# Norm clamp for the query/key l2-norm in the second attention moved from VectorE to GpSimd, with the norm buffer doubled

A Trainium2 kernel in raw Bass, reviewed for correctness before it was run.

## The reference

~~~python
import numpy as np
import jax
import jax.numpy as jnp
def _softmax(x, axis=-1):
    return jax.nn.softmax(x, axis=axis)
def _gelu(x):
    return jax.nn.gelu(x, approximate=True)
def _silu(x):
    return jax.nn.silu(x)
def _sigmoid(x):
    return jax.nn.sigmoid(x)
def _layernorm(x, axis=-1, eps=1e-05):
    m = jnp.mean(x, axis=axis, keepdims=True)
    v = jnp.var(x, axis=axis, keepdims=True)
    return (x - m) / jnp.sqrt(v + eps)
def _scatter_add(tgt, idx, src, axis=0):
    return tgt.at[idx].add(src)
def _segment_sum(src, seg, n):
    return jax.ops.segment_sum(src, seg, n)
kernel_name = 'mk_seq_postln_d1_jaxref_r4_b46bf4'
def setup_inputs(seed: int=0):
    np.random.seed(seed)
    _w = jnp.asarray
    def _L0_attn_setup():
        import jax, jax.numpy as jnp
        import numpy as np
        BATCH, SEQ, D_MODEL = (2, 1024, 256)
        N_HEADS = 16
        HEAD_DIM = D_MODEL // N_HEADS
        WINDOW = 128
        EPS = 1e-05
        def layer_norm(x, g, b):
            m = x.mean(-1, keepdims=True)
            v = ((x - m) ** 2).mean(-1, keepdims=True)
            return (x - m) * jax.lax.rsqrt(v + EPS) * g + b
        def sliding_window_attn(q, k, v, window, scale):
            B, H, S, D = q.shape
            W = window
            C = S // W
            qc = q.reshape(B, H, C, W, D)
            kc = k.reshape(B, H, C, W, D)
            vc = v.reshape(B, H, C, W, D)
            kprev = jnp.pad(kc, ((0, 0), (0, 0), (1, 0), (0, 0), (0, 0)))[:, :, :C]
            vprev = jnp.pad(vc, ((0, 0), (0, 0), (1, 0), (0, 0), (0, 0)))[:, :, :C]
            kcat = jnp.concatenate([kprev, kc], axis=3)
            vcat = jnp.concatenate([vprev, vc], axis=3)
            scores = jnp.einsum('bhcqd,bhckd->bhcqk', qc, kcat) * scale
            i = jnp.arange(W)[:, None]
            j = jnp.arange(2 * W)[None, :]
            band = (j >= i + 1) & (j <= i + W)
            cidx = jnp.arange(C)[:, None, None]
            valid = band[None] & ((cidx > 0) | (j[None] >= W))
            scores = jnp.where(valid[None, None], scores, -jnp.inf)
            attn = jax.nn.softmax(scores, axis=-1)
            out = jnp.einsum('bhcqk,bhckd->bhcqd', attn, vcat)
            return out.reshape(B, H, S, D)
        key = jax.random.key(seed)
        ks = jax.random.split(key, 8)
        s = 0.02
        d = D_MODEL
        return {'x': jax.random.normal(ks[0], (BATCH, SEQ, d), dtype=jnp.float32), 'w_qkv': jax.random.normal(ks[1], (3 * d, d), dtype=jnp.float32) * s, 'w_o': jax.random.normal(ks[2], (d, d), dtype=jnp.float32) * s, 'ln1_g': jnp.ones((d,), jnp.float32), 'ln1_b': jnp.zeros((d,), jnp.float32), 'ln2_g': jnp.ones((d,), jnp.float32), 'ln2_b': jnp.zeros((d,), jnp.float32), 'mlp_w1': jax.random.normal(ks[3], (4 * d, d), dtype=jnp.float32) * s, 'mlp_b1': jnp.zeros((4 * d,), jnp.float32), 'mlp_w2': jax.random.normal(ks[4], (d, 4 * d), dtype=jnp.float32) * s, 'mlp_b2': jnp.zeros((d,), jnp.float32)}
    _L0_attn_in = _L0_attn_setup()
    def _L0_ffn_setup():
        import jax, jax.numpy as jnp
        import numpy as np
        DIM = 256
        DEPTH = 2
        HEADS = 8
        DIM_HEAD = 64
        WINDOW = 128
        INNER = HEADS * DIM_HEAD
        HID = int(DIM * 4 * 2 / 3)
        B, N = (2, 2048)
        QK_SCALE = 8.0
        def shift_token(t):
            t1, t2 = jnp.split(t, 2, axis=-1)
            t2 = jnp.pad(t2, ((0, 0), (1, 0), (0, 0)))[:, :-1]
            return jnp.concatenate([t1, t2], axis=-1)
        def l2norm(t):
            return t / jnp.clip(jnp.linalg.norm(t, axis=-1, keepdims=True), 1e-12)
        def rotate_half(x):
            x1, x2 = jnp.split(x, 2, axis=-1)
            return jnp.concatenate([-x2, x1], axis=-1)
        def rotary_xpos(q, k):
            n = q.shape[-2]
            half_idx = jnp.arange(0, DIM_HEAD, 2, dtype=jnp.float32)
            inv_freq = 1.0 / 10000.0 ** (half_idx / DIM_HEAD)
            t = jnp.arange(n, dtype=jnp.float32)
            freqs = t[:, None] * inv_freq[None, :]
            freqs = jnp.concatenate([freqs, freqs], axis=-1)
            base = (half_idx + 0.4 * DIM_HEAD) / (1.4 * DIM_HEAD)
            power = (t - n // 2) / float(WINDOW // 2)
            scale = base[None, :] ** power[:, None]
            scale = jnp.concatenate([scale, scale], axis=-1)
            cos, sin = (jnp.cos(freqs), jnp.sin(freqs))
            q = q * cos * scale + rotate_half(q) * sin * scale
            k = k * cos / scale + rotate_half(k) * sin / scale
            return (q, k)
        def local_attention(q, k, v):
            b, h, n, d = q.shape
            w = n // WINDOW
            bq = q.reshape(b, h, w, WINDOW, d) * QK_SCALE
            bk = k.reshape(b, h, w, WINDOW, d)
            bv = v.reshape(b, h, w, WINDOW, d)
            def look_around(t):
                p = jnp.pad(t, ((0, 0), (0, 0), (1, 0), (0, 0), (0, 0)))
                return jnp.concatenate([p[:, :, :w], p[:, :, 1:]], axis=3)
            bk, bv = (look_around(bk), look_around(bv))
            bt = jnp.arange(n).reshape(w, WINDOW)
            btp = jnp.pad(bt, ((1, 0), (0, 0)), constant_values=-1)
            btk = jnp.concatenate([btp[:w], btp[1:]], axis=1)
            sim = jnp.einsum('bhwid,bhwjd->bhwij', bq, bk)
            i = bt[:, :, None]
            j = btk[:, None, :]
            mask = (i < j) | (i > j + WINDOW) | (j == -1)
            sim = jnp.where(mask, -jnp.finfo(sim.dtype).max, sim)
            attn = jax.nn.softmax(sim, axis=-1)
            out = jnp.einsum('bhwij,bhwjd->bhwid', attn, bv)
            return out.reshape(b, h, n, d)
        def _layer(x, wqkv, qs, ksc, wo, lg, lb, w1, b1, w2, b2):
            b, n, _ = x.shape
            h = shift_token(x)
            qkv = h @ wqkv
            q, k, v = jnp.split(qkv, 3, axis=-1)
            to_heads = lambda t: t.reshape(b, n, HEADS, DIM_HEAD).transpose(0, 2, 1, 3)
            q, k, v = (to_heads(q), to_heads(k), to_heads(v))
            q = l2norm(q) * qs
            k = l2norm(k) * ksc
            q, k = rotary_xpos(q, k)
            o = local_attention(q, k, v)
            o = o.transpose(0, 2, 1, 3).reshape(b, n, INNER)
            x = x + o @ wo
            h = shift_token(x)
            mu = h.mean(-1, keepdims=True)
            var = h.var(-1, keepdims=True)
            h = (h - mu) / jnp.sqrt(var + 1e-05) * lg + lb
            h = h @ w1 + b1
            a, g = jnp.split(h, 2, axis=-1)
            h = a * jax.nn.gelu(g, approximate=False)
            x = x + h @ w2 + b2
            return x
        key = jax.random.key(seed)
        ks = jax.random.split(key, 6)
        return {'x': jax.random.normal(ks[0], (B, N, DIM), jnp.float32), 'wqkv': jax.random.normal(ks[1], (DEPTH, DIM, 3 * INNER), jnp.float32) * 0.02, 'q_scale': jnp.ones((DEPTH, DIM_HEAD), jnp.float32), 'k_scale': jnp.ones((DEPTH, DIM_HEAD), jnp.float32), 'wo': jax.random.normal(ks[2], (DEPTH, INNER, DIM), jnp.float32) * 0.02, 'ln_g': jnp.ones((DEPTH, DIM), jnp.float32), 'ln_b': jnp.zeros((DEPTH, DIM), jnp.float32), 'w1': jax.random.normal(ks[3], (DEPTH, DIM, 2 * HID), jnp.float32) * 0.02, 'b1': jnp.zeros((DEPTH, 2 * HID), jnp.float32), 'w2': jax.random.normal(ks[4], (DEPTH, HID, DIM), jnp.float32) * 0.02, 'b2': jnp.zeros((DEPTH, DIM), jnp.float32)}
    _L0_ffn_in = _L0_ffn_setup()
    _d = {'L0_attn_x': _L0_attn_in['x'], 'L0_attn_w_qkv': _L0_attn_in['w_qkv'], 'L0_attn_w_o': _L0_attn_in['w_o'], 'L0_attn_ln1_g': _L0_attn_in['ln1_g'], 'L0_attn_ln1_b': _L0_attn_in['ln1_b'], 'L0_attn_ln2_g': _L0_attn_in['ln2_g'], 'L0_attn_ln2_b': _L0_attn_in['ln2_b'], 'L0_attn_mlp_w1': _L0_attn_in['mlp_w1'], 'L0_attn_mlp_b1': _L0_attn_in['mlp_b1'], 'L0_attn_mlp_w2': _L0_attn_in['mlp_w2'], 'L0_attn_mlp_b2': _L0_attn_in['mlp_b2'], 'L0_ffn_wqkv': _L0_ffn_in['wqkv'], 'L0_ffn_q_scale': _L0_ffn_in['q_scale'], 'L0_ffn_k_scale': _L0_ffn_in['k_scale'], 'L0_ffn_wo': _L0_ffn_in['wo'], 'L0_ffn_ln_g': _L0_ffn_in['ln_g'], 'L0_ffn_ln_b': _L0_ffn_in['ln_b'], 'L0_ffn_w1': _L0_ffn_in['w1'], 'L0_ffn_b1': _L0_ffn_in['b1'], 'L0_ffn_w2': _L0_ffn_in['w2'], 'L0_ffn_b2': _L0_ffn_in['b2']}
    _x0 = _d['L0_attn_x']
    _d['L0_attn_x'] = jax.random.normal(jax.random.fold_in(jax.random.key(seed), 1), (2, 2048, 256), dtype=_x0.dtype)
    del _x0
    return _d
def reference(L0_attn_x, L0_attn_w_qkv, L0_attn_w_o, L0_attn_ln1_g, L0_attn_ln1_b, L0_attn_ln2_g, L0_attn_ln2_b, L0_attn_mlp_w1, L0_attn_mlp_b1, L0_attn_mlp_w2, L0_attn_mlp_b2, L0_ffn_wqkv, L0_ffn_q_scale, L0_ffn_k_scale, L0_ffn_wo, L0_ffn_ln_g, L0_ffn_ln_b, L0_ffn_w1, L0_ffn_b1, L0_ffn_w2, L0_ffn_b2):
    def _L0_attn_ref(x, w_qkv, w_o, ln1_g, ln1_b, ln2_g, ln2_b, mlp_w1, mlp_b1, mlp_w2, mlp_b2):
        import jax, jax.numpy as jnp
        import numpy as np
        BATCH, SEQ, D_MODEL = (2, 1024, 256)
        N_HEADS = 16
        HEAD_DIM = D_MODEL // N_HEADS
        WINDOW = 128
        EPS = 1e-05
        def layer_norm(x, g, b):
            m = x.mean(-1, keepdims=True)
            v = ((x - m) ** 2).mean(-1, keepdims=True)
            return (x - m) * jax.lax.rsqrt(v + EPS) * g + b
        def sliding_window_attn(q, k, v, window, scale):
            B, H, S, D = q.shape
            W = window
            C = S // W
            qc = q.reshape(B, H, C, W, D)
            kc = k.reshape(B, H, C, W, D)
            vc = v.reshape(B, H, C, W, D)
            kprev = jnp.pad(kc, ((0, 0), (0, 0), (1, 0), (0, 0), (0, 0)))[:, :, :C]
            vprev = jnp.pad(vc, ((0, 0), (0, 0), (1, 0), (0, 0), (0, 0)))[:, :, :C]
            kcat = jnp.concatenate([kprev, kc], axis=3)
            vcat = jnp.concatenate([vprev, vc], axis=3)
            scores = jnp.einsum('bhcqd,bhckd->bhcqk', qc, kcat) * scale
            i = jnp.arange(W)[:, None]
            j = jnp.arange(2 * W)[None, :]
            band = (j >= i + 1) & (j <= i + W)
            cidx = jnp.arange(C)[:, None, None]
            valid = band[None] & ((cidx > 0) | (j[None] >= W))
            scores = jnp.where(valid[None, None], scores, -jnp.inf)
            attn = jax.nn.softmax(scores, axis=-1)
            out = jnp.einsum('bhcqk,bhckd->bhcqd', attn, vcat)
            return out.reshape(B, H, S, D)
        B, S, D = x.shape
        H, hd = (N_HEADS, HEAD_DIM)
        scale = 1.0 / np.sqrt(hd).astype(np.float32)
        h = layer_norm(x, ln1_g, ln1_b)
        qkv = (h @ w_qkv.T).reshape(B, S, 3, H, hd)
        q = jnp.transpose(qkv[:, :, 0], (0, 2, 1, 3))
        k = jnp.transpose(qkv[:, :, 1], (0, 2, 1, 3))
        v = jnp.transpose(qkv[:, :, 2], (0, 2, 1, 3))
        attn = sliding_window_attn(q, k, v, WINDOW, scale)
        attn = jnp.transpose(attn, (0, 2, 1, 3)).reshape(B, S, D)
        x = x + attn @ w_o.T
        h = layer_norm(x, ln2_g, ln2_b)
        h = jax.nn.gelu(h @ mlp_w1.T + mlp_b1, approximate=False)
        return x + h @ mlp_w2.T + mlp_b2
    def _L0_ffn_ref(x, wqkv, q_scale, k_scale, wo, ln_g, ln_b, w1, b1, w2, b2):
        import jax, jax.numpy as jnp
        import numpy as np
        DIM = 256
        DEPTH = 2
        HEADS = 8
        DIM_HEAD = 64
        WINDOW = 128
        INNER = HEADS * DIM_HEAD
        HID = int(DIM * 4 * 2 / 3)
        B, N = (2, 2048)
        QK_SCALE = 8.0
        def shift_token(t):
            t1, t2 = jnp.split(t, 2, axis=-1)
            t2 = jnp.pad(t2, ((0, 0), (1, 0), (0, 0)))[:, :-1]
            return jnp.concatenate([t1, t2], axis=-1)
        def l2norm(t):
            return t / jnp.clip(jnp.linalg.norm(t, axis=-1, keepdims=True), 1e-12)
        def rotate_half(x):
            x1, x2 = jnp.split(x, 2, axis=-1)
            return jnp.concatenate([-x2, x1], axis=-1)
        def rotary_xpos(q, k):
            n = q.shape[-2]
            half_idx = jnp.arange(0, DIM_HEAD, 2, dtype=jnp.float32)
            inv_freq = 1.0 / 10000.0 ** (half_idx / DIM_HEAD)
            t = jnp.arange(n, dtype=jnp.float32)
            freqs = t[:, None] * inv_freq[None, :]
            freqs = jnp.concatenate([freqs, freqs], axis=-1)
            base = (half_idx + 0.4 * DIM_HEAD) / (1.4 * DIM_HEAD)
            power = (t - n // 2) / float(WINDOW // 2)
            scale = base[None, :] ** power[:, None]
            scale = jnp.concatenate([scale, scale], axis=-1)
            cos, sin = (jnp.cos(freqs), jnp.sin(freqs))
            q = q * cos * scale + rotate_half(q) * sin * scale
            k = k * cos / scale + rotate_half(k) * sin / scale
            return (q, k)
        def local_attention(q, k, v):
            b, h, n, d = q.shape
            w = n // WINDOW
            bq = q.reshape(b, h, w, WINDOW, d) * QK_SCALE
            bk = k.reshape(b, h, w, WINDOW, d)
            bv = v.reshape(b, h, w, WINDOW, d)
            def look_around(t):
                p = jnp.pad(t, ((0, 0), (0, 0), (1, 0), (0, 0), (0, 0)))
                return jnp.concatenate([p[:, :, :w], p[:, :, 1:]], axis=3)
            bk, bv = (look_around(bk), look_around(bv))
            bt = jnp.arange(n).reshape(w, WINDOW)
            btp = jnp.pad(bt, ((1, 0), (0, 0)), constant_values=-1)
            btk = jnp.concatenate([btp[:w], btp[1:]], axis=1)
            sim = jnp.einsum('bhwid,bhwjd->bhwij', bq, bk)
            i = bt[:, :, None]
            j = btk[:, None, :]
            mask = (i < j) | (i > j + WINDOW) | (j == -1)
            sim = jnp.where(mask, -jnp.finfo(sim.dtype).max, sim)
            attn = jax.nn.softmax(sim, axis=-1)
            out = jnp.einsum('bhwij,bhwjd->bhwid', attn, bv)
            return out.reshape(b, h, n, d)
        def _layer(x, wqkv, qs, ksc, wo, lg, lb, w1, b1, w2, b2):
            b, n, _ = x.shape
            h = shift_token(x)
            qkv = h @ wqkv
            q, k, v = jnp.split(qkv, 3, axis=-1)
            to_heads = lambda t: t.reshape(b, n, HEADS, DIM_HEAD).transpose(0, 2, 1, 3)
            q, k, v = (to_heads(q), to_heads(k), to_heads(v))
            q = l2norm(q) * qs
            k = l2norm(k) * ksc
            q, k = rotary_xpos(q, k)
            o = local_attention(q, k, v)
            o = o.transpose(0, 2, 1, 3).reshape(b, n, INNER)
            x = x + o @ wo
            h = shift_token(x)
            mu = h.mean(-1, keepdims=True)
            var = h.var(-1, keepdims=True)
            h = (h - mu) / jnp.sqrt(var + 1e-05) * lg + lb
            h = h @ w1 + b1
            a, g = jnp.split(h, 2, axis=-1)
            h = a * jax.nn.gelu(g, approximate=False)
            x = x + h @ w2 + b2
            return x
        for l in range(DEPTH):
            x = _layer(x, wqkv[l], q_scale[l], k_scale[l], wo[l], ln_g[l], ln_b[l], w1[l], b1[l], w2[l], b2[l])
        return x
    x = L0_attn_x
    x = _layernorm(x + _L0_attn_ref(x, L0_attn_w_qkv, L0_attn_w_o, L0_attn_ln1_g, L0_attn_ln1_b, L0_attn_ln2_g, L0_attn_ln2_b, L0_attn_mlp_w1, L0_attn_mlp_b1, L0_attn_mlp_w2, L0_attn_mlp_b2), axis=-1)
    x = _layernorm(x + _L0_ffn_ref(x, L0_ffn_wqkv, L0_ffn_q_scale, L0_ffn_k_scale, L0_ffn_wo, L0_ffn_ln_g, L0_ffn_ln_b, L0_ffn_w1, L0_ffn_b1, L0_ffn_w2, L0_ffn_b2), axis=-1)
    return x
_drawn_inputs = setup_inputs
def setup_inputs(seed=0):
    import zlib
    import numpy as np
    out = dict(_drawn_inputs(seed))
    spreads = {'L0_attn_ln1_g': (1.0, 0.6),
     'L0_attn_ln1_b': (0.0, 0.8),
     'L0_attn_ln2_g': (1.0, 0.6),
     'L0_attn_ln2_b': (0.0, 2.0),
     'L0_attn_mlp_b1': (0.0, 1.427),
     'L0_attn_mlp_b2': (0.0, 0.561),
     'L0_ffn_q_scale': (1.0, 0.6),
     'L0_ffn_k_scale': (1.0, 0.6),
     'L0_ffn_ln_g': (1.0, 0.6),
     'L0_ffn_ln_b': (0.0, 0.8),
     'L0_ffn_b1': (0.0, 0.8),
     'L0_ffn_b2': (0.0, 0.1)}
    factors = {'L0_attn_w_qkv': 7.77,
     'L0_attn_w_o': 7.586,
     'L0_ffn_wqkv': 3.442,
     'L0_ffn_wo': 3.396,
     'L0_attn_mlp_w1': 2.894}
    for name, (base, spread) in spreads.items():
        noise = np.random.default_rng([zlib.crc32(name.encode()), seed]).standard_normal(out[name].shape)
        drawn = base * np.exp(spread * noise) if base else spread * noise
        out[name] = jnp.asarray(drawn.astype(out[name].dtype))
    for name, factor in factors.items():
        out[name] = (out[name] * factor).astype(out[name].dtype)
    return out
~~~

## The kernel before

This version passed the check below.

Parts that the change does not touch are left out, as marked.

~~~python
from contextlib import ExitStack
import concourse.bass as bass
import numpy as np
from concourse import mybir
F32 = mybir.dt.float32
F32R = mybir.dt.float32r
I32 = mybir.dt.int32
ALU = mybir.AluOpType
ACT = mybir.ActivationFunctionType
AX = mybir.AxisListType
P = 128
B, SEQ, D = 2, 2048, 256
TOK = B * SEQ
NCH = TOK // P
U = 4
ITERS = NCH // U
KD = D // P
GT = 4 * P
NGRP = TOK // GT
LAYERS = 2
EPS = 1e-5
RING = 4
SPLIT = 8
VRING = 4
MASKED = -1.0e30
BIG = 3.0e38
class Attention:
    def __init__(self, heads, dim, rows, row_step):
        self.NH, self.DH = heads, dim
        self.NP = heads // 2
        self.R = rows
        self.RS = row_step
        self.HPT = P // row_step
        self.NT = heads // self.HPT
        self.OC = heads * dim
        self.KO = self.OC // P
        self.QKV = 3 * self.OC
# ... lines 38 to 41 left out
ATT_A = Attention(heads=16, dim=16, rows=32, row_step=32)
ATT_B = Attention(heads=8, dim=64, rows=64, row_step=64)
# ... lines 44 to 56 left out
MLP_A = Mlp(4 * D, False, (0, 4, 5, 6, 7, 3), (1, 2), (0, 1), 4)
MLP_B = Mlp(int(D * 4 * 2 / 3), True, (0, 2, 6, 7, 1, 3), (4, 5), (0, 2), 2)
WA = max(ATT_A.WCOLS, ATT_B.WCOLS)
WM = max(MLP_A.WCOLS, MLP_B.WCOLS)
A_FIRST, A_LAST = -4, NCH + 2
# ... lines 62 to 69 left out
A_PIECES = (0, 1, 3, 4, 2, 5, 6, 7)
# ... lines 71 to 78 left out
B_FIRST, B_LAST = -3, NCH + 2
# ... lines 80 to 85 left out
def b_projected(n, part):
    return [(1, 2, 5), (3, 4, 6)][n][part] if n < 2 else 3 * n + (2, 1, 3)[part]
def b_steps():
    return range(B_FIRST, B_LAST)
def build(nc, io):
    x_state = nc.dram_tensor("x_state", ((LAYERS + 1) * TOK, D), F32, kind="Internal").ap()
    x_state_sh = nc.dram_tensor("x_state_sh", ((LAYERS + 1) * (TOK + P), P), F32, kind="Internal").ap()
    x_mid = nc.dram_tensor("x_mid", (TOK, D), F32, kind="Internal").ap()
    x_mid_sh = nc.dram_tensor("x_mid_sh", (TOK + P, P), F32, kind="Internal").ap()
    inverse_rows = nc.dram_tensor("inverse_rows", (2 * 32, P), F32, kind="Internal").ap()
    ctx = ExitStack()
    with ctx:
        def sbuf(name, shape, dt=F32, at=ctx):
            return at.enter_context(nc.sbuf_tensor(name, shape, dt))
        def sem(name):
            return ctx.enter_context(nc.semaphore(name))
        psum = ctx.enter_context(nc.psum_tensor("psum", [P, 8, 512], F32))
        bank = [psum[:, i, :] for i in range(8)]
        work = bank[0:3]
        scores = bank[3:5]
        probs_t = bank[5:7]
        heads_out = bank[7]
        w_raw = sbuf("w_raw", [P, max(WA, WM)])
        wa_hi, wa_lo = sbuf("wa_hi", [P, WA], F32R), sbuf("wa_lo", [P, WA], F32R)
        wm_hi, wm_lo = sbuf("wm_hi", [P, WM], F32R), sbuf("wm_lo", [P, WM], F32R)
        ident = sbuf("ident", [P, P])
        zero_row = sbuf("zero_row", [P, 2, P])
        minus_half = sbuf("minus_half", [P, 16])
        b_inv = sbuf("b_inv", [P, 32])
        b_inv_turned = sbuf("b_inv_turned", [P, 32])
        vec_a = sbuf("vec_a", [P, 16])
        vec_b = sbuf("vec_b", [P, 16])
        row_b2 = sbuf("row_b2", [P, D])
        g_in = [sbuf(f"g_in{i}", [P, 4, 3, P]) for i in range(2)]
        g_z = sbuf("g_z", [P, 4, D])
        warm = sbuf("warm", [P, 1])
        f_stats = sbuf("f_stats", [P, 4, 6])
        f_mv = sbuf("f_mv", [P, 4, 2])
        f_ve = sbuf("f_ve", [P, 4])
        f_rstd = sbuf("f_rstd", [P, 4])
        g_stats = sbuf("g_stats", [P, 4, 6])
        g_mv = sbuf("g_mv", [P, 4, 2])
        g_ve = sbuf("g_ve", [P, 4])
        g_rstd = sbuf("g_rstd", [P, 4])
        g_h32 = sbuf("g_h32", [P, KD, GT])
        g_h_hi, g_h_lo = sbuf("g_h_hi", [P, KD, GT], F32R), sbuf("g_h_lo", [P, KD, GT], F32R)
        y_out = sbuf("y_out", [P, 2, D])
        x_in = sbuf("x_in", [P, U, 2, P])
        x_res = sbuf("x_res", [P, 2, D])
        b_h_hi, b_h_lo = sbuf("b_h_hi", [P, 2, D], F32R), sbuf("b_h_lo", [P, 2, D], F32R)
        h_hi, h_lo = b_h_hi[:, 0, :], b_h_lo[:, 0, :]
        a_o_hi, a_o_lo = b_h_hi[:, 1, :], b_h_lo[:, 1, :]
        mask = sbuf("mask", [P, 2 * P])
        mask0 = sbuf("mask0", [P, 2 * P])
        rope_in = sbuf("rope_in", [P, U, D])
        rope_scale = sbuf("rope_scale", [P, 4, 64])
        head_t, a_o = rope_in[:, 2:4, :].rearrange("p a d -> p (a d)"), mask[:]
        b_ctx = ExitStack()
        v_tok = [sbuf(f"v_tok{i}", [P, 512], at=b_ctx) for i in range(U)]
        masked = sbuf("masked", [P, 2, 4, 2, P], at=b_ctx)
        b_probs = sbuf("b_probs", [P, 2, 4, 2, P], at=b_ctx)
        b_pt = sbuf("b_pt", [P, 2, 4, 2, P], at=b_ctx)
        neg_max = sbuf("neg_max", [P, 2, 4], at=b_ctx)
        row_sum = sbuf("row_sum", [P, 2, 8], at=b_ctx)
        b_o = sbuf("b_o", [P, 512], at=b_ctx)
        b_o_hi = sbuf("b_o_hi", [P, 512], F32R, b_ctx)
        sbuf("b_gap", [P, 16], at=b_ctx)
        b_inv_t = sbuf("b_inv_t", [P, 2, 4, P], at=b_ctx)
        b_o_lo = sbuf("b_o_lo", [P, 512], F32R, b_ctx)
        qk = [g_h32, g_z[:].rearrange("p (a c) d -> p a (c d)", a=2)]
        q_t_hi, q_t_lo = [sbuf(f"q_t_{h}", [P, 4, P], F32R, b_ctx) for h in ("hi", "lo")]
        k_t_hi, k_t_lo = [sbuf(f"k_t_{h}", [P, 4, 3, P], F32R, b_ctx) for h in ("hi", "lo")]
        sbuf("b_space", [P, 1544], at=b_ctx)
        squares = [sbuf("q_sq", [P, 2, 512], at=b_ctx), sbuf("k_sq", [P, 2, 512], at=b_ctx)]
        g_in_flat = [t[:].rearrange("p c a d -> p (c a d)") for t in g_in]
        cos_part = [g_in_flat[0][:, 512 * i:512 * i + 512] for i in range(2)]
        rope = g_in_flat[0][:, 1024:1280].rearrange("p (a d) -> p a d", a=4)
        norm2, norm2c, rnorm = [g_in_flat[0][:, 1280 + 16 * i:1296 + 16 * i] for i in range(3)]
        rot = [g_in_flat[1][:, 512 * i:512 * i + 512] for i in range(2)]
        b_ctx.close()
        a_ctx = ExitStack()
        z = sbuf("z", [P, D], at=a_ctx)
        h32 = sbuf("h32", [P, D], at=a_ctx)
        stats = sbuf("stats", [P, 6], at=a_ctx)
        mean_var = sbuf("mean_var", [P, 2], at=a_ctx)
        var_eps = sbuf("var_eps", [P, 1], at=a_ctx)
        rstd = sbuf("rstd", [P, 1], at=a_ctx)
        q_twice = sbuf("q_twice", [P, 16, 2, 16], at=a_ctx)
        k_twice = sbuf("k_twice", [P, 16, 2, 16], at=a_ctx)
        q_rounded = sbuf("q_rounded", [P, 4, P], F32R, a_ctx)
        q_t = sbuf("q_t", [P, 4, 2, P], F32R, a_ctx)
        k_t = [sbuf(f"k_t_{h}", [P, 4, 3, P], F32R, a_ctx) for h in ("high", "low")]
        row_kind = sbuf("row_kind", [P, 2], at=a_ctx)
        sbuf("a_space", [P, 1534], at=a_ctx)
        v_aug = sbuf("v_aug", [P, VRING, 16, 32], at=a_ctx)
        a_probs = sbuf("a_probs", [P, 2, 4, P], at=a_ctx)
        a_neg_max = sbuf("a_neg_max", [P, 2, 4, 4], at=a_ctx)
        p_now, p_before = [sbuf(n, [P, 4, 4, P], at=a_ctx) for n in ("p_now", "p_before")]
        not_yet = sbuf("not_yet", [P, P], at=a_ctx)
        big = sbuf("big", [P, 1], at=a_ctx)
        wm_raw = sbuf("wm_raw", [P, MLP_A.WCOLS], at=a_ctx)
        a_inv = sbuf("a_inv", [P, 16], at=a_ctx)
        a_ctx.close()
        m_ctx = ExitStack()
        gate = [sbuf(f"gate{i}", [P, GT], at=m_ctx) for i in range(RING)]
        hid = [sbuf(f"hid{i}", [P, GT], at=m_ctx) for i in range(RING)]
        u_hi = sbuf("u_hi", [P, 8, GT], F32R, m_ctx)
        sbuf("m_space", [P, 40], at=m_ctx)
        g_fin = sbuf("g_fin", [P, 4, D], at=m_ctx)
        g_sum = [None, sbuf("g_sum1", [P, 4, D], at=m_ctx)]
        u_lo = sbuf("u_lo", [P, 8, GT], F32R, m_ctx)
        g_old = [None, sbuf("g_old1", [P, 4, D], at=m_ctx)]
        g_new = sbuf("g_new", [P, 4, D], at=m_ctx)
        g_old[0] = sbuf("g_old0", [P, 4, D], at=m_ctx)
        g_sum[0] = sbuf("g_sum0", [P, 4, D], at=m_ctx)
        m_ctx.close()
        consts_loaded = sem("consts_loaded")
        consts_set = sem("consts_set")
        first_zero_stored = sem("first_zero_stored")
        zero_rows_stored = sem("zero_rows_stored")
        wa_loaded, wm_loaded = sem("wa_loaded"), sem("wm_loaded")
        wa_split, wm_split = sem("wa_split"), sem("wm_split")
        wa_hi_done, wm_hi_done = sem("wa_hi_done"), sem("wm_hi_done")
        def sems(prefix, names):
            return {n: sem(f"{prefix}_{n}") for n in names.split()}
        SA = sems("a", """load0 load1 load2 load3 res0 res1 store0 store1 params phase_set
            ln_step ln_rstd z_ready xt_ready h32_ready h_hi h_lo
            projected v_copied qk_twice stack_t kt_hi kt_lo qt_rounded qt_ready
            scores_ready max_ready exp_ready pt_ready pt_copied select_ready pv_done head_copied
            out_steps o_ready o_hi o_lo y_ready""")
        SB = sems("b", """load0 load1 load2 load3 res0 res1 store0 store1 params
            xt_ready h_hi h_lo projected v_copied q_squared k_squared norm2_part norm2_ready rnorm_ready
            rope_ready q_parts k_parts q_rot k_rot qk_t kt_hi qt_hi kt_copied qt_copied
            scores_ready max_ready exp_ready pt_ready pt_act pt_dve pv_done
            inv_ready inv_turned inv_stored inv_spread0 inv_spread1 o_scaled o_hi o_lo wo_ready y_ready""")
        mlp_names = """load0 load1 old0 old1 store out_store params stats aggr var rstd z_ready xt_ready h32_ready h_hi h_lo h_lo_pool
            in_ready gate_ready hid_ready u_hi u_lo_dve u_lo_pool y_ready y_added res_ready
            f_sum f_stats f_var f_rstd fin_ready"""
        MA = sems("ma", " ".join(n for n in mlp_names.split() if n not in ("hid_ready", "u_lo_pool", "out_store")))
        MB = sems("mb", mlp_names)
        def mlp_behind(layer):
            return (MLP_A, MA) if layer == 0 else (MLP_B, MB)
        def next_layer(layer):
            return 0 if layer is None else layer + 1
        block = ctx.enter_context(nc.Block())
        def load_attention_weights(sp, which, splits):
            if splits is not None:
                sp.wait_ge(wm_split, splits * SPLIT)
            sp.dma_start(w_raw[:, 0:which.shape[-1]], which).then_inc(wa_loaded, 16)
        def load_mlp_weights(sp, which, splits):
            sp.wait_ge(wa_split, splits * SPLIT)
            sp.dma_start(w_raw[:, 0:which.shape[-1]], which).then_inc(wm_loaded, 16)
        def sp_attention_a(sp):
            S = SA
            def load(n):
# ... lines 241 to 823 left out
        B_LOWS = [("u_lo_dve", 1), ("u_lo_pool", 1), ("u_lo_dve", 2), ("u_lo_pool", 2), ("u_lo_pool", 3), ("u_lo_dve", 3)]
# ... lines 825 to 931 left out
        def dve_attention_a(v):
            c, S = ATT_A, SA
            W0, W1, W2 = bank[0], bank[1], bank[2]
            picks = not_yet[:].bitcast(I32).unsqueeze(1).to_broadcast([P, 4, P])
            def heads(ap):
                return ap.rearrange("p (h d) -> p h d", d=c.DH)
            def x_of(m):
# ... lines 939 to 977 left out
            def maxima(i):
                n, r = a_round(i)
                s = psum[:, 4 + 2 * (i % 2):6 + 2 * (i % 2), :].rearrange("p b (j a k) -> p (b j) a k", j=2, a=2)
                now = a_keys(n)[1]
                if i == 0:
                    v.wait_ge(S["params"], 32)
                    v.wait_ge(consts_set, 1)
                v.wait_ge(S["scores_ready"], i + 1)
                data = big[:].unsqueeze(2).to_broadcast([P, 4, P]) if a_batch_first(n) else s[:, :, 1 - now, :]
                nc.vector.copy_predicated(s[:, :, now, :], picks, data).then_inc(S["max_ready"], 1)
                v.wait_ge(S["max_ready"], 2 * i + 1)
                nc.vector.tensor_reduce(a_neg_max[:, n % 2, r, :], s[:, :, now, :], AX.X, ALU.min).then_inc(S["max_ready"], 1)
            def normalize_heads(n):
                v.wait_ge(S["out_steps"], a_out_step(n, 0))
                src = bank[a_heads_bank(n)].rearrange("p (h d) -> p h d", d=32)
                nc.vector.reciprocal(a_inv[:], src[:, :, 16]).then_inc(S["o_ready"], 1)
                v.wait_ge(S["o_ready"], 2 * n + 1)
                nc.vector.tensor_tensor(heads(a_o), src[:, :, 0:16], a_inv[:].unsqueeze(2).to_broadcast([P, 16, 16]),
                                        ALU.mult).then_inc(S["o_ready"], 1)
            def split_o(n):
                v.wait_ge(S["o_hi"], n + 1)
                nc.vector.tensor_tensor(a_o_lo, bank[a_heads_bank(n)][:, D:2 * D], a_o_hi.bitcast(F32), ALU.subtract).then_inc(S["o_lo"], 1)
            def add_residual(n):
                v.wait_ge(S["out_steps"], a_out_step(n, 2))
                v.wait_ge(S[f"res{n % 2}"], 16 * (n // 2 + 1))
                v.wait_ge(S[f"store{n % 2}"], 16 + 16 * (n // 2))
                nc.vector.tensor_tensor(y_out[:, n % 2, :], a_out(n)[:, 0:D], x_res[:, n % 2, :], ALU.add).then_inc(S["y_ready"], 1)
            for s in a_steps():
                if s == NCH:
                    add_residual(NCH - 3)
                if a_chunk(s - 2) and s != NCH + 1:
                    normalize_heads(s - 2)
                if a_chunk(s):
                    maxima(4 * s)
                    maxima(4 * s + 1)
                if a_chunk(s + 2):
                    gain_bias(s + 2)
                if s + 2 == 0:
                    for k, i in enumerate(A_PIECES):
                        if k == 4:
                            layer_norm_stats(1)
                        split_low(v, nc.vector, w_raw, wa_lo, wa_hi, wa_hi_done, wa_split, c.WCOLS, i, 0, k)
                if a_chunk(s - 2) and s != NCH - 1:
                    split_o(s - 2)
                if s == NCH - 1:
                    dve_mlp(v, MLP_A, MA, None, opening=2)
                if a_chunk(s + 3):
                    normalize(s + 3)
                if s == NCH - 2:
                    dve_mlp(v, MLP_A, MA, None, opening=1)
                if a_chunk(s + 4) and s + 4 != 1:
                    layer_norm_stats(s + 4)
                if s == NCH - 3:
                    dve_mlp(v, MLP_A, MA, None, opening=0)
                if a_chunk(s):
                    maxima(4 * s + 2)
                    maxima(4 * s + 3)
                if s == NCH - 1:
                    dve_mlp(v, MLP_A, MA, None, opening=3)
                    split_o(NCH - 3)
                elif s == NCH:
                    normalize_heads(NCH - 1)
                    add_residual(NCH - 2)
                elif a_chunk(s - 2):
                    add_residual(s - 2)
                if a_chunk(s + 1):
                    finish_q_t(s + 1)
                    low_k_t(s + 1)
        def dve_attention(v, layer, opening=False):
            c, S, g0 = ATT_B, SB, layer * NCH
            W0, W1, W2, O = bank[0], bank[2], bank[1], bank[3]
            def heads(ap):
                return ap.rearrange("p (h d) -> p h d", d=c.DH)
            def h_low(n):
                v.wait_ge(S["h_hi"], g0 + n + 1)
                nc.vector.tensor_tensor(b_h_lo[:, n % 2, :], W2[:, 0:D], b_h_hi[:, n % 2, :].bitcast(F32),
                                        ALU.subtract).then_inc(S["h_lo"], 1)
            def norms(n, i):
                v.wait_ge(S[["q_squared", "k_squared"][i]], g0 + n + 1)
                nc.vector.tensor_reduce(norm2[:, 8 * i:8 * i + 8], heads(squares[i][:, n % 2, :]), AX.X,
                                        ALU.add).then_inc(S["norm2_part"], 1)
                if i == 0:
                    v.wait_ge(S["norm2_part"], 2 * (g0 + n) + 2)
                    if g0 + n > 0:
                        v.wait_ge(S["rnorm_ready"], g0 + n)
                    nc.vector.tensor_scalar_max(norm2c[:], norm2[:], 1e-24).then_inc(S["norm2_ready"], 1)
            def rotate_q(n):
                v.wait_ge(S["rope_ready"], g0 + n + 1)
                rotate(nc.vector, 0, n, S["q_parts"])
                v.wait_ge(S["q_parts"], 4 * (g0 + n) + 3)
                nc.vector.tensor_tensor(cos_part[0][:], cos_part[0][:], squares[0][:, n % 2, :], ALU.add).then_inc(S["q_parts"], 1)
            def rotate_first_k():
                if g0 > 0:
                    v.wait_ge(S["k_rot"], g0)
                v.wait_ge(S["norm2_part"], 2 * g0 + 1)
                rotate(nc.vector, 1, 0, S["k_parts"])
                v.wait_ge(S["k_parts"], 4 * g0 + 3)
                nc.vector.tensor_tensor(cos_part[1][:], cos_part[1][:], squares[1][:, 0, :], ALU.add).then_inc(S["k_parts"], 1)
            def scale_rotated(n):
                v.wait_ge(S["rnorm_ready"], g0 + n + 1)
                if g0 + n > 0:
                    v.wait_ge(S["qk_t"], 2 * (g0 + n))
                for i, summed, done in ((0, "q_parts", "q_rot"), (1, "k_parts", "k_rot")):
                    v.wait_ge(S[summed], 4 * (g0 + n) + 4)
                    r = rnorm[:, 8 * i:8 * i + 8].unsqueeze(2).to_broadcast([P, c.NH, c.DH])
                    nc.vector.tensor_tensor(heads(rot[i][:]), heads(cos_part[i][:]), r, ALU.mult).then_inc(S[done], 1)
            def k_t_low(n):
                v.wait_ge(S["kt_hi"], g0 + n + 1)
                nc.vector.tensor_tensor(k_t_lo[:, :, n % 3, :], W1[:].rearrange("p (t q) -> p t q", q=P),
                                        k_t_hi[:, :, n % 3, :].bitcast(F32), ALU.subtract).then_inc(S["kt_copied"], 1)
            def q_t_low(n):
                v.wait_ge(S["qt_hi"], g0 + n + 1)
                nc.vector.tensor_tensor(q_t_lo[:], W0[:].rearrange("p (t q) -> p t q", q=P), q_t_hi[:].bitcast(F32),
                                        ALU.subtract).then_inc(S["qt_copied"], 1)
            def maxima(n, r):
                i = 2 * (g0 + n) + r
                if n + r == 0:
                    v.wait_ge(S["params"], 64 + 16 * layer)
                v.wait_ge(S["scores_ready"], i + 1)
                if i >= 2:
                    v.wait_ge(S["exp_ready"], i - 1)
                now = a_keys(n)[1]
                at = slice(now * P, now * P + P) if b_batch_first(n) else slice(0, 2 * P)
                for k in range(4):
                    out = masked[:, r, k, :, :].rearrange("p a q -> p (a q)")
                    src = bank[4 + 2 * r + k % 2][:, (k // 2) * 256:(k // 2) * 256 + 256]
                    ins = nc.vector.tensor_tensor_reduce(out[:, at], src[:, at], (mask if now else mask0)[:, at], -1.0, BIG,
                                                         ALU.add, ALU.min, neg_max[:, r, k:k + 1])
                ins.then_inc(S["max_ready"], 1)
            def copy_probs(n, r):
                i = 2 * (g0 + n) + r
                v.wait_ge(S["pt_ready"], i + 1)
                if i >= 2:
                    v.wait_ge(S["pv_done"], i - 1)
                b_copy_probs(nc.vector.tensor_copy, n, r, 1).then_inc(S["pt_dve"], 1)
            def invert_sums(n):
                v.wait_ge(S["exp_ready"], 2 * (g0 + n) + 2)
                nc.vector.reciprocal(b_inv[:, 0:c.NH], row_sum[:, n % 2, :]).then_inc(S["inv_ready"], 1)
                v.wait_ge(S["inv_ready"], g0 + n + 1)
                if g0 + n > 0:
                    v.wait_ge(S["inv_stored"], 16 * (g0 + n))
                nc.vector.transpose(b_inv_turned[:], b_inv[:]).then_inc(S["inv_turned"], 1)
            def scale_o(n):
                v.wait_ge(S[f"inv_spread{n % 2}"], 32 * ((g0 + n) // 2) + 32)
                v.wait_ge(S["pv_done"], 2 * (g0 + n) + 2)
                if n == 0:
                    v.wait_ge(zero_rows_stored, layer * 32 + 16)
                if g0 + n > 0:
                    v.wait_ge(S["o_lo"], g0 + n)
                nc.vector.tensor_tensor(b_o[:].rearrange("p (t q) -> p t q", q=P), O[:].rearrange("p (t q) -> p t q", q=P),
                                        b_inv_t[:, n % 2, :, :], ALU.mult).then_inc(S["o_scaled"], 1)
            def add_residual(n):
                v.wait_ge(S["wo_ready"], g0 + n + 1)
                v.wait_ge(S[f"res{n % 2}"], 16 * ((g0 + n) // 2 + 1))
                v.wait_ge(S[f"store{n % 2}"], 32 + 32 * ((g0 + n) // 2))
                nc.vector.tensor_tensor(y_out[:, n % 2, :], bank[b_out(n)][:, 0:D], x_res[:, n % 2, :], ALU.add).then_inc(S["y_ready"], 1)
            if opening == 1:
                v.wait_ge(S["h_hi"], g0 + 2)
                nc.vector.tensor_tensor(b_h_lo[:].rearrange("p n d -> p (n d)"), bank[mlp_behind(layer)[0].Z[0]][:],
                                        b_h_hi[:].rearrange("p n d -> p (n d)").bitcast(F32), ALU.subtract).then_inc(S["h_lo"], 2)
                return
            if opening == 2:
                norms(0, 1)
# ... lines 1141 to 1209 left out
        def rotate(engine, i, n, done):
# ... lines 1211 to 1214 left out
            engine.tensor_tensor(cos_part[i][:].rearrange("p (h d) -> p h d", d=64), x, table(2 * i, 0, 64),
                                 ALU.mult).then_inc(done, 1)
            s = squares[i][:, n % 2, :].rearrange("p (h d) -> p h d", d=64)
            engine.tensor_tensor(s[:, :, 0:half], x[:, :, half:64], table(2 * i + 1, 0, half), ALU.mult).then_inc(done, 1)
            engine.tensor_tensor(s[:, :, half:64], x[:, :, 0:half], table(2 * i + 1, half, 64), ALU.mult).then_inc(done, 1)
# ... lines 1220 to 1500 left out
        def act_attention(a, layer, opening=False):
# ... lines 1502 to 1508 left out
            def copy_qk(n, i):
# ... lines 1510 to 1514 left out
                nc.scalar.activation(qk[i][:, n % 2, :], src[:], ACT.Copy)
                nc.scalar.activation(squares[i][:, n % 2, :], src[:], ACT.Square).then_inc(S[squared], 1)
            def copy_v(n):
                a.wait_ge(S["projected"], 3 * g0 + b_projected(n, 2))
# ... lines 1519 to 1653 left out
        def _(a):
            act_attention_a(a)
            act_mlp(a, MLP_A, MA, None)
            for layer in range(LAYERS):
                act_attention(a, layer)
                act_mlp(a, MLP_B, MB, layer)
        def pool_attention_a(pool):
            S = SA
            def inverse_std(m):
                pool.wait_ge(S["ln_step"], 3 * m + 3)
                if m > 0:
                    pool.wait_ge(S["z_ready"], m)
                nc.gpsimd.tensor_tensor(rstd[:], var_eps[:], minus_half[:, 0:1], ALU.pow).then_inc(S["ln_rstd"], 1)
            def h_high(m):
                pool.wait_ge(S["h32_ready"], m + 1)
                pool.wait_ge(S["projected"], 2 * m)
                nc.gpsimd.tensor_copy(h_hi, h32[:]).then_inc(S["h_hi"], 1)
            def h_low(m):
                pool.wait_ge(S["h_hi"], m + 1)
                nc.gpsimd.tensor_tensor(h_lo, h32[:], h_hi.bitcast(F32), ALU.subtract).then_inc(S["h_lo"], 1)
            def select(i):
                r = i % 4
                pool.wait_ge(S["pt_copied"], i + 1)
                now, before = p_now[:, r, :, :], p_before[:, r, :, :]
                if not a_batch_first(i // 4):
                    nc.gpsimd.affine_select(before, now, [[0, 4], [-1, P]], ALU.is_ge, 0.0, base=-1, channel_multiplier=1)
                nc.gpsimd.affine_select(now, now, [[0, 4], [1, P]], ALU.is_ge, 0.0, base=0, channel_multiplier=-1).then_inc(
                    S["select_ready"], 1)
            nc.gpsimd.memset(v_aug[:].rearrange("p n h d -> p (n h d)"), 1.0).then_inc(S["phase_set"], 1)
            pool.wait_ge(consts_set, 1)
            for s in a_steps():
                if s == -2:
                    h_low(0)
                    inverse_std(1)
                if s == 0:
                    h_low(1)
                if a_chunk(s - 1):
                    select(4 * s - 2)
                    select(4 * s - 1)
                if 5 <= s < 5 + SPLIT:
                    split_low(pool, nc.gpsimd, wm_raw, wm_lo, wm_hi, wm_hi_done, wm_split, MLP_A.WCOLS, s - 5, 0)
                if a_chunk(s):
                    select(4 * s)
                if a_chunk(s):
                    select(4 * s + 1)
                if s == NCH - 1:
                    pool_mlp(pool, MLP_A, MA, None, opening=1)
                if a_chunk(s + 4) and s + 4 != 1:
                    inverse_std(s + 4)
                if a_chunk(s + 2) and s >= 0:
                    h_high(s + 2)
                    h_low(s + 2)
                if s == NCH - 3:
                    pool_mlp(pool, MLP_A, MA, None, opening=0)
            pool.wait_ge(S["y_ready"], NCH)
        def pool_attention(pool, layer, opening=False):
            S, g0 = SB, layer * NCH
            def tables(n):
                pool.wait_ge(S[f"load{n % U}"], b_load_count(layer, n))
                if n == 0:
                    pool.wait_ge(S["params"], 64 + 16 * layer)
                if g0 + n > 0:
                    pool.wait_ge(S["q_parts"], 4 * (g0 + n))
                    pool.wait_ge(S["k_parts"], 4 * (g0 + n))
                nc.gpsimd.tensor_tensor(rope[:].rearrange("p a d -> p (a d)"), rope_in[:, n % U, :],
                                        rope_scale[:].rearrange("p a d -> p (a d)"), ALU.mult).then_inc(S["rope_ready"], 1)
            def rotate_k(n):
                if g0 + n > 0:
                    pool.wait_ge(S["k_rot"], g0 + n)
                pool.wait_ge(S["rope_ready"], g0 + n + 1)
                pool.wait_ge(S["norm2_part"], 2 * (g0 + n) + 1)
                rotate(nc.gpsimd, 1, n, S["k_parts"])
                pool.wait_ge(S["k_parts"], 4 * (g0 + n) + 3)
                nc.gpsimd.tensor_tensor(cos_part[1][:], cos_part[1][:], squares[1][:, n % 2, :], ALU.add).then_inc(S["k_parts"], 1)
            def inverse_norms(n):
                if g0 + n > 0:
                    pool.wait_ge(S["k_rot"], g0 + n)
                pool.wait_ge(S["norm2_ready"], g0 + n + 1)
                nc.gpsimd.tensor_tensor(rnorm[:], norm2c[:], minus_half[:], ALU.pow).then_inc(S["rnorm_ready"], 1)
            def o_low(n):
                pool.wait_ge(S["o_hi"], g0 + n + 1)
                nc.gpsimd.tensor_tensor(b_o_lo[:], b_o[:], b_o_hi[:].bitcast(F32), ALU.subtract).then_inc(S["o_lo"], 1)
            if opening:
                for n in range(2):
                    tables(n)
                    if n == 1:
                        rotate_k(n)
                    inverse_norms(n)
                return
            for s in b_steps():
                if s == 0:
                    pool_mlp(pool, *mlp_behind(layer), None if layer == 0 else layer - 1, opening="finish")
                if b_chunk(s - 2):
                    o_low(s - 2)
                if s == NCH - 1:
                    pool_mlp(pool, MLP_B, MB, layer, opening=0)
                if s == NCH:
                    pool_mlp(pool, MLP_B, MB, layer, opening=1)
                if 5 <= s < 5 + 2 * SPLIT and s % 2 == 1:
                    split_low(pool, nc.gpsimd, w_raw, wm_lo, wm_hi, wm_hi_done, wm_split, MLP_B.WCOLS, (s - 5) // 2, layer + 1)
                if b_chunk(s + 1) and s + 1 > 1:
                    inverse_norms(s + 1)
                if b_chunk(s + 2) and s + 2 > 1:
                    tables(s + 2)
                if b_chunk(s + 2) and s + 2 > 1:
                    rotate_k(s + 2)
            pool.wait_ge(S["y_ready"], g0 + NCH)
        def pool_mlp(pool, c, S, layer, opening=None):
            def inverse_std(t):
                pool.wait_ge(S["var"], t + 1)
                nc.gpsimd.tensor_tensor(g_rstd[:], g_ve[:], minus_half[:, 0:4], ALU.pow).then_inc(S["rstd"], 1)
            def h_low(t):
                pool.wait_ge(S["h_hi"], t + 1)
                nc.gpsimd.tensor_tensor(g_h_lo[:, 0, :], g_h32[:, 0, :], g_h_hi[:, 0, :].bitcast(F32),
                                        ALU.subtract).then_inc(S["h_lo_pool"], 1)
            def residual(t, slot, steady):
                pool.wait_ge(S[f"load{slot}"], m_load_count(c, t, slot))
                if steady:
                    pool.wait_ge(S["fin_ready"], t - 1)
                src = g_in[slot][:, :, 0:2, :] if c is MLP_A else g_in[slot][:, :, 0:3:2, :]
                for i in range(2):
                    half = slice(i * P, i * P + P)
                    ins = nc.gpsimd.tensor_tensor(g_sum[slot][:, :, half], src[:, :, i, :],
                                                  row_b2[:, half].unsqueeze(1).to_broadcast([P, 4, P]), ALU.add)
                ins.then_inc(S["res_ready"], 1)
            def low(t, f):
                pool.wait_ge(S["u_hi"], t * c.NF + (f + 1))
                nc.gpsimd.tensor_tensor(u_lo[:, f, :], hid[f % RING][:], u_hi[:, f, :].bitcast(F32),
                                        ALU.subtract).then_inc(S["u_lo_pool"], 1)
            def inverse_std_behind(t, at=slice(0, 4), more=0):
                pool.wait_ge(S["f_var"], t + 1 + more)
                nc.gpsimd.tensor_tensor(f_rstd[:, at], f_ve[:, at], minus_half[:, at], ALU.pow).then_inc(S["f_rstd"], 1)
            def group(t, slot, more, before, steady, pieces):
                overlap = not more and next_layer(layer) < LAYERS
                if c.gated and pieces:
                    pool.wait_ge(S["f_sum"], t)
                for i in pieces:
                    split_low(pool, nc.gpsimd, w_raw, wa_lo, wa_hi, wa_hi_done, wa_split, ATT_B.WCOLS, i,
                              1 if layer is None else layer + 2)
                if more:
                    inverse_std(t + 1)
                if c.gated:
                    low(t, 1)
                if overlap:
                    inverse_std_behind(t - 1)
                if c.gated:
                    low(t, 3)
                    low(t, 4)
                elif more:
                    pool.wait_ge(S["z_ready"], t + 2)
                residual(t, slot, steady)
                if more:
                    h_low(t + 1)
                if before and not overlap:
                    inverse_std_behind(t - 1)
# ... lines 1809 to 1822 left out
            if next_layer(layer) >= LAYERS:
                inverse_std_behind(base + (NGRP - 1), slice(0, 2))
                inverse_std_behind(base + (NGRP - 1), slice(2, 4), 1)
        @block.gpsimd
        def _(pool):
            pool_attention_a(pool)
# ... lines 1829 to 1866 left out
def rope_tables():
# ... lines 1868 to 1879 left out
    return np.tile(np.concatenate(parts, 1).astype(np.float32), (B, 1))
def kernel(L0_attn_x, L0_attn_w_qkv, L0_attn_w_o, L0_attn_ln1_g, L0_attn_ln1_b, L0_attn_ln2_g, L0_attn_ln2_b,
# ... lines 1882 to 1893 left out
    H = MLP_B.H
# ... lines 1895 to 1918 left out
    for name, arr in data.items():
        arrays[f"in_{name}"] = np.ascontiguousarray(arr)
        io[name] = nc.dram_tensor(f"in_{name}", arrays[f"in_{name}"].shape, F32, kind="ExternalInput").ap()
    io["out"] = nc.dram_tensor("out_x", (TOK, D), F32, kind="ExternalOutput").ap()
# ... lines 1923 to 1926 left out
~~~

## The change

The sums of squares for q and k are still reduced on VectorE, but the clamp against 1e-24 now runs on GpSimd, directly before the power that turns it into the inverse norm. This takes one small instruction and two waits off VectorE's critical stream. `norm2` becomes two 16-column buffers selected by chunk parity, so VectorE can reduce the next chunk while GpSimd still reads the current one. `norm2c` and `rnorm` move up by 16 columns in the same scratch space inside `g_in[0]`.

~~~diff
--- before.py
+++ after.py
@@ -159,9 +159,10 @@
         squares = [sbuf("q_sq", [P, 2, 512], at=b_ctx), sbuf("k_sq", [P, 2, 512], at=b_ctx)]
         g_in_flat = [t[:].rearrange("p c a d -> p (c a d)") for t in g_in]
         cos_part = [g_in_flat[0][:, 512 * i:512 * i + 512] for i in range(2)]
         rope = g_in_flat[0][:, 1024:1280].rearrange("p (a d) -> p a d", a=4)
-        norm2, norm2c, rnorm = [g_in_flat[0][:, 1280 + 16 * i:1296 + 16 * i] for i in range(3)]
+        norm2 = [g_in_flat[0][:, 1280 + 16 * i:1296 + 16 * i] for i in range(2)]
+        norm2c, rnorm = [g_in_flat[0][:, 1312 + 16 * i:1328 + 16 * i] for i in range(2)]
         rot = [g_in_flat[1][:, 512 * i:512 * i + 512] for i in range(2)]
         b_ctx.close()
         a_ctx = ExitStack()
         z = sbuf("z", [P, D], at=a_ctx)
@@ -1053,15 +1054,12 @@
                 nc.vector.tensor_tensor(b_h_lo[:, n % 2, :], W2[:, 0:D], b_h_hi[:, n % 2, :].bitcast(F32),
                                         ALU.subtract).then_inc(S["h_lo"], 1)
             def norms(n, i):
                 v.wait_ge(S[["q_squared", "k_squared"][i]], g0 + n + 1)
-                nc.vector.tensor_reduce(norm2[:, 8 * i:8 * i + 8], heads(squares[i][:, n % 2, :]), AX.X,
+                if g0 + n > 1:
+                    v.wait_ge(S["rnorm_ready"], g0 + n - 1)
+                nc.vector.tensor_reduce(norm2[n % 2][:, 8 * i:8 * i + 8], heads(squares[i][:, n % 2, :]), AX.X,
                                         ALU.add).then_inc(S["norm2_part"], 1)
-                if i == 0:
-                    v.wait_ge(S["norm2_part"], 2 * (g0 + n) + 2)
-                    if g0 + n > 0:
-                        v.wait_ge(S["rnorm_ready"], g0 + n)
-                    nc.vector.tensor_scalar_max(norm2c[:], norm2[:], 1e-24).then_inc(S["norm2_ready"], 1)
             def rotate_q(n):
                 v.wait_ge(S["rope_ready"], g0 + n + 1)
                 rotate(nc.vector, 0, n, S["q_parts"])
                 v.wait_ge(S["q_parts"], 4 * (g0 + n) + 3)
@@ -1727,8 +1725,10 @@
                 nc.gpsimd.tensor_tensor(cos_part[1][:], cos_part[1][:], squares[1][:, n % 2, :], ALU.add).then_inc(S["k_parts"], 1)
             def inverse_norms(n):
                 if g0 + n > 0:
                     pool.wait_ge(S["k_rot"], g0 + n)
+                pool.wait_ge(S["norm2_part"], 2 * (g0 + n) + 2)
+                nc.gpsimd.tensor_scalar_max(norm2c[:], norm2[n % 2][:], 1e-24).then_inc(S["norm2_ready"], 1)
                 pool.wait_ge(S["norm2_ready"], g0 + n + 1)
                 nc.gpsimd.tensor_tensor(rnorm[:], norm2c[:], minus_half[:], ALU.pow).then_inc(S["rnorm_ready"], 1)
             def o_low(n):
                 pool.wait_ge(S["o_hi"], g0 + n + 1)
~~~

## The check

The check is the build for the chip, then a run in the instruction-level simulator with its race detector on. The run must end, and the outputs must be finite and agree with the reference within bounds. The ways it can end:

A. it passes
B. a data race: two accesses to the same memory (SBUF, PSUM or DRAM) that nothing orders, a PSUM bank conflict among them
C. a semaphore race: a wait that different increments can meet, or an increment or clear that is not ordered with a wait and can change what the wait sees
D. deadlock or hang: instructions wait on each other for ever, whether the build finds the cycle, the simulator stops, or the run times out
E. NaN or inf turns up in an output or on the way
F. wrong values: finite, but they differ from the reference by more than the check allows
G. a read of memory that was never written or still holds another tile's data, or an access out of bounds
H. the build refuses the kernel: no space, an operand or instruction that the hardware rules do not allow, or a check of the builder such as low-precision accumulation
I. the chip stops the program with an error

## The review, before the run

Order of risk: reuse of `norm2`, orderings that the removed VectorE waits gave for free, the moved scratch columns, deadlock, the operation on GpSimd.

**norm2, written by VectorE and read by GpSimd.** Each chunk adds two to `norm2_part`, k first and then q. The clamp waits `2 * (g0 + n) + 2`, so both halves have landed and all 16 columns are written. Only VectorE increments this semaphore, in program order, so no other increment can meet the wait.

For reuse, `norms(n, i)` waits `rnorm_ready >= g0 + n - 1`. That value means `inverse_norms` of global chunk `g0 + n - 2` has completed. Its clamp, the last reader of `norm2[n % 2]`, comes before the pow on GpSimd with a wait on `norm2_ready` between them. Parity survives the layer change because NCH = 32 is even: chunk 0 of layer 1 waits for 31, which covers chunk 30 and the same buffer. Chunks 0 and 1 of layer 0 need no wait.

**norm2c and rnorm.** The clamp and the pow are both on GpSimd, and the read after write is guarded by `pool.wait_ge(S["norm2_ready"], g0 + n + 1)`. The next clamp overwrites `norm2c` only after `k_rot >= g0 + n`. That follows `scale_rotated(n - 1)`, which itself waited for the previous pow. The same wait protects `rnorm` from its VectorE reader, as before.

**Waits VectorE no longer makes.** The old clamp waited `norm2_part` for the q reduce. After that, `rotate_q(n)` overwrites `squares[0][:, n % 2, :]`, which that reduce reads. This is now a write after read on one in-order engine with no semaphore between. The passing version already has this pattern on GpSimd: `affine_select(before, now, ...)` followed by `affine_select(now, now, ...)` without a wait. It should therefore be accepted on VectorE too. This place deserves the least trust.

The old clamp also waited `rnorm_ready >= g0 + n`. `scale_rotated(n - 1)` waits for exactly that value. `rotate_q(n)` waits `rope_ready` of `tables(n)`, which follows `inverse_norms(n - 1)` on GpSimd. No visible VectorE operation that could fall between reads or writes what `inverse_norms` touches.

**squares[1].** `rotate_k` and `rotate_first_k` still wait `2 * (g0 + n) + 1`, which is the k reduce.

**Scratch columns.** The buffers are 1280–1296, 1296–1312, 1312–1328 and 1328–1344, and `g_in[0]` has 4·3·128 = 1536 columns. They do not touch `rope` (1024–1280). All of them, old and new, lie in chunk 3, piece 1 (1280–1408), so the MLP readers and the reload cover the same piece as before. GpSimd's last accesses come before `rnorm_ready` and so before `k_rot`. A reload guarded by the end of `scale_rotated`, as `cos_part` needs, covers them too; that SP code is left out.

**Deadlock.** The new VectorE wait in `norms(n, 1)`, for `g0 + n - 1`, is the value the old `norms(n - 1, 0)` already waited for earlier in the stream. VectorE's waits are weaker overall. GpSimd waits for the q reduce where it used to wait for the clamp right behind it. `inverse_norms(n)` needs `scale_rotated(n - 1)`, as before. No new cycle appears.

**norm2_ready** changes its incrementing engine, but still rises once per chunk in order. Its only visible waiter is GpSimd.

**Operation and numerics.** The clamp is an fp32 SBUF-to-SBUF single-source operation with an immediate. It involves no PSUM, and every partition stays in its own lane. The 1e-24 bound and the following pow are unchanged. The remaining doubt is whether the builder offers `tensor_scalar_max` on GpSimd; no other such call is visible there, although `tensor_tensor`, `tensor_copy` and `memset` are used.

Chances: A 0.83, B 0.07, C 0.01, D 0.02, E 0.005, F 0.015, G 0.01, H 0.035, I 0.005.

Forecast: A.

## The result

The version failed with a data race.

~~~text
RaceCondition: Single-core race (core 0)
WRITE(q_sq) without proper synchronization with prior op READ(q_sq) which is DVE instruction #973, but this WRITE is only synchronized with DVE instructions through #967.
Prior Instruction I-17761 : DVE TensorReduce wait:S[b_q_squared]>=1 out=[dt.float32@g_in0_set+1280:[[1536, 128], [1, 8]]] in=[dt.float32@q_sq_set:[[1024, 128], [64, 8], [1, 64]]] op=AluOpType.add axis=AxisListType.X  update:S[b_norm2_part]++1
Current Instruction I-17764 : DVE TensorTensor out=[dt.float32@q_sq_set:[[1024, 128], [64, 8], [1, 32]]] in=[dt.float32@g_h32_set+32:[[1024, 128], [64, 8], [1, 32]], dt.float32@g_in0_set+1088:[[1536, 128], [0, 8], [1, 32]]] op=AluOpType.mult  update:S[b_q_parts]++1
~~~

## The repair

A later version passed the same check. Against the failing version:

~~~diff
--- before.py
+++ after.py
@@ -1055,18 +1055,19 @@
                                         ALU.subtract).then_inc(S["h_lo"], 1)
             def norms(n, i):
                 v.wait_ge(S[["q_squared", "k_squared"][i]], g0 + n + 1)
                 if g0 + n > 1:
                     v.wait_ge(S["rnorm_ready"], g0 + n - 1)
                 nc.vector.tensor_reduce(norm2[n % 2][:, 8 * i:8 * i + 8], heads(squares[i][:, n % 2, :]), AX.X,
                                         ALU.add).then_inc(S["norm2_part"], 1)
             def rotate_q(n):
                 v.wait_ge(S["rope_ready"], g0 + n + 1)
+                v.wait_ge(S["norm2_part"], 2 * (g0 + n) + 2)
                 rotate(nc.vector, 0, n, S["q_parts"])
                 v.wait_ge(S["q_parts"], 4 * (g0 + n) + 3)
                 nc.vector.tensor_tensor(cos_part[0][:], cos_part[0][:], squares[0][:, n % 2, :], ALU.add).then_inc(S["q_parts"], 1)
             def rotate_first_k():
                 if g0 > 0:
                     v.wait_ge(S["k_rot"], g0)
                 v.wait_ge(S["norm2_part"], 2 * g0 + 1)
                 rotate(nc.vector, 1, 0, S["k_parts"])
                 v.wait_ge(S["k_parts"], 4 * g0 + 3)
~~~

## Why

The deleted line `v.wait_ge(S["norm2_part"], 2 * (g0 + n) + 2)` in `norms` did two jobs. It held the clamp until both reduces had written `norm2`. It was also the point at which VectorE learned that its own q reduce had finished. The change moved the clamp to GpSimd and the wait went with it, so the second job was left undone.

The q reduce in `norms(n, 0)` reads `squares[0][:, n % 2, :]`. Later on VectorE, `rotate_q(n)` calls `rotate(nc.vector, 0, n, S["q_parts"])`. That call first writes `cos_part[0]`, then writes `s[:, :, 0:half]` and `s[:, :, half:64]`, where `s` is the same half of `squares[0]`. This is a write after a read on one engine.

The message fits chunk 0 of layer 0. The prior operation waits `S[b_q_squared]>=1`, so g0 + n + 1 = 1. Its output at `g_in0_set+1280` is the first eight columns of `norm2[0]`, so i = 0. The current operation reads `g_in0_set+1088`, which is 1024 + 64: the second rope table, used by the first write to `s`. It writes 8 heads of 32 columns into `q_sq`. The checker found this write ordered only behind VectorE instructions through #967, while the reduce is #973.

No remaining wait in the printed code closes the gap for chunk 0 of layer 0:
- `rope_ready >= g0 + n + 1` comes from `tables(n)` on GpSimd. For chunk 0, `tables` waits only for a load and for `params`. For later chunks it waits for `q_parts` and `k_parts` of the chunk before.
- GpSimd's own wait for the q reduce is in `inverse_norms(n)`. That comes after `tables(n)`, both in the opening and in the step loop, where `inverse_norms(s + 1)` precedes `tables(s + 2)`. So that wait does not stand behind `rope_ready` of the same chunk.
- The wait `S["q_parts"], 4 * (g0 + n) + 3` comes after the writes to `s`.
- The new `rnorm_ready` wait in `norms` speaks of chunk n − 2 and protects `norm2`.

Whether later chunks have the same gap depends on the order of VectorE's steps, which is left out; the run shows the first report only.

The repair is one line in `rotate_q`, before `rotate`: `v.wait_ge(S["norm2_part"], 2 * (g0 + n) + 2)`. Each chunk adds two to `norm2_part`, and only VectorE increments it. That value therefore means both reduces of chunk n have completed. Both writes to `s` then lie behind the read. This is a real semaphore order, with the same threshold the deleted wait had, so it cures the fault and does not merely hide the report. It costs VectorE a wait on work that precedes it in its own stream, and the run with it passes.

The two `norm2` buffers, the shifted `norm2c` and `rnorm`, and the clamp on GpSimd are untouched by the repair and passed with it. They are not the fault.

The evidence does not settle why the checker accepts the pair of `affine_select` calls in `select`, where the second overwrites `now` after the first has read it, with no wait between. That pair differs in engine, and there the write covers exactly the pattern that was read.

## On a chip

Harm on a chip is not shown and looks unlikely: VectorE executes in order, the hazard is a write after a read, and the `cos_part` multiply stands between the reduce and the overwrite. The Trainium skill, page "VectorE: DVE Perf Modes", reports stale data for an unsynchronised same-engine read after a write, and says one intervening VectorE operation removed it; it reports nothing for this direction. That no harm follows is an inference from that page and the code, not a measurement.

## The review in hindsight

The review found the exact place: `rotate_q(n)` overwriting `squares[0][:, n % 2, :]` after the q reduce, "with no semaphore between". It named this the place of least trust, then gave B 0.07 and forecast A.

The step that went wrong is "It should therefore be accepted on VectorE too." It took one passing pair of `affine_select` calls on GpSimd as the checker's rule for a pair on another engine with another access shape. That carry-over was not checked.

Closer evidence was in view. `rotate_first_k` runs on VectorE and overwrites `squares[1]`, which VectorE's own k reduce read. Before `rotate(nc.vector, 1, 0, ...)` it has `v.wait_ge(S["norm2_part"], 2 * g0 + 1)`. That is the same hazard on the same engine and the same kind of instruction, and it carries a wait. The review cited that wait under **squares[1]** as safe, but did not note that in `rotate_first_k` it guards one VectorE instruction against another, and so is the counterpart of the wait that, as the review itself saw, the q side had just lost.

The rest holds: the `norm2` parity, the counts, the scratch columns, the absence of a deadlock and the clamp on GpSimd all survive unchanged in the version that passed.

## What to carry to other kernels

When an instruction moves to another engine and takes its wait along, list everything that came after that wait on the old engine and depended on it, including reuse of buffers that the same engine had read. The race detector reported a write after a read between two VectorE instructions, so engine order alone did not satisfy it. To judge whether an unsynchronised pair will be accepted, compare it with a twin on the same engine in the same kernel; a passing pair on another engine with another access pattern proved a poor guide.
